# A change to a kernel

A Trainium2 kernel in raw Bass. Each change is traced through the code before it is run; then its result is given, and at the end why.

## The inputs

From the reference program:

~~~python
kernel_name = 'mk_conv_seq_d2_conv_nchw384_r4_236d52'
~~~

The reference program's inputs, by name, type and shape:

~~~text
x: float32 [32, 96, 16, 16]
L0_conv_qkv_w: float32 [96, 288]
L0_conv_qkv_b: float32 [288]
L0_conv_proj_w: float32 [96, 96]
L0_conv_proj_b: float32 [96]
L0_conv_rel_bias: float32 [225, 12]
L0_conv_norm1_g: float32 [96]
L0_conv_norm1_b: float32 [96]
L0_conv_norm2_g: float32 [96]
L0_conv_norm2_b: float32 [96]
L0_conv_fc1_w: float32 [96, 384]
L0_conv_fc1_b: float32 [384]
L0_conv_fc2_w: float32 [384, 96]
L0_conv_fc2_b: float32 [96]
L1_conv_ln_g: float32 [96, 16, 16]
L1_conv_ln_b: float32 [96, 16, 16]
L1_conv_wq_p: float32 [8, 12, 12]
L1_conv_bq_p: float32 [8, 12]
L1_conv_wq_d: float32 [96, 1, 3, 3]
L1_conv_bq_d: float32 [96]
L1_conv_wk_p: float32 [8, 12, 12]
L1_conv_bk_p: float32 [8, 12]
L1_conv_wk_d: float32 [96, 1, 3, 3]
L1_conv_bk_d: float32 [96]
L1_conv_wv_p: float32 [8, 12, 12]
L1_conv_bv_p: float32 [8, 12]
L1_conv_wv_d: float32 [96, 1, 3, 3]
L1_conv_bv_d: float32 [96]
L1_conv_alpha: float32 [8]
L1_conv_w_f: float32 [96, 96]
L1_conv_b_f: float32 [96]
~~~

## The kernel

This version passes the check below. Parts that the changes do not touch are left out, as marked.

~~~python
from contextlib import ExitStack
import numpy as np
import concourse.bass as bass
from concourse import mybir
ALU = mybir.AluOpType
ACT = mybir.ActivationFunctionType
AX_X = mybir.AxisListType.X
F32 = mybir.dt.float32
B, C, H, W = 32, 96, 16, 16
N = H * W
HEADS, HD = 12, 8
WS, SS = 8, 4
WN = WS * WS
GROUP = 4
NG = HEADS // GROUP
PAIRS = 2
HP = HEADS // 2
SC = HEADS * WN
VC = HD + 1
HID = 4 * C
HT = HID // 128
REL = 2 * WS - 1
NH2, HC = 8, 12
HALF_C = C // 2
TILE_HEADS = 4
ROUNDS = NH2 // TILE_HEADS
EPS = 1e-5
SCALE = HD ** -0.5
PADW = W + 2
SIDE = 3
TAPS = SIDE * SIDE
STACK = SIDE * HC + SIDE + 1
PATCH = (H - 1) * PADW + W
CHUNK = 2 * N
# ... lines 35 to 38 left out
def need(engine, semaphore, count):
    if isinstance(count, int) and count <= 0:
        return
    engine.wait_ge(semaphore, count)
def led_image_loop(engine, step):
# ... lines 44 to 47 left out
    image_loop(engine, step, tail=2)
    step(B, B // 2, 0)
def image_loop(engine, step, tail=1, lead=1, between=None, start=0):
    for half in range(lead):
        for par in range(2):
            if half * 2 + par >= start:
                step(half * 2 + par, half, par)
        if between:
            between(half)
    with engine.Fori(lead, B // 2 - tail) as i:
        step(i * 2, i, 0)
        step(i * 2 + 1, i, 1)
    for half in range(B // 2 - tail, B // 2):
        step(half * 2, half, 0)
        step(half * 2 + 1, half, 1)
def real(t):
    return not isinstance(t, int) or 0 <= t < B
def up_to(t):
    return min(t + 1, B) if isinstance(t, int) else t + 1
def past(t):
    return isinstance(t, int) and t >= B
def fill(nc, free, square, count):
    for _ in range(count):
        nc.tensor.matmul(free, square, square, start=True, stop=True, skip_group_check=True)
def is_image(t, other):
    return isinstance(t, int) and t == other
def build(nc, a):
    ctx = ExitStack()
    with ctx:
        def sb(name, shape, dt=F32):
            return ctx.enter_context(nc.sbuf_tensor(name, shape, dt))
        def sem(name):
            return ctx.enter_context(nc.semaphore(name))
        stream = sb("stream", [C, B * N])
        ident = sb("ident", [128, 128])
# ... lines 83 to 89 stand in the diff
            ("final", [C, 128]), ("final_b", [C, 1]), ("alpha", [C, 1]))}
        weights_in = sem("weights_in")
        zeroed_final = sem("zeroed_final")
        with ExitStack() as p1:
            window_attention(nc, p1, a, sem, stream, ident, center, average, w, weights_in, zeroed_final)
# ... lines 95 to 101 stand in the diff
    return ap.rearrange("p (r c) -> p r c", c=width)
def shifted(ap, p):
    rows = grid(ap)
    if p == 0:
        return rows[:, :, SS:SS + WS]
    wrapped = rows[:, :, WS + SS:W]
    return bass.AP(wrapped.tensor, wrapped.offset, [*wrapped.ap[:-1], [-(WS + SS), 2], [1, SS]])
def window_rows(ap, p):
    return ap.rearrange("p (r c) -> p r c", c=WS) if p == 0 else ap.rearrange("p (r b c) -> p r b c", b=2, c=SS)
def weight_loads(a, w):
    def column(name, k=0, n=C):
        return a[name][k * n:(k + 1) * n].rearrange("(c a) -> c a", a=1)
# ... lines 114 to 120 stand in the diff
        (w["ln_b"][:, :], a["L1_conv_ln_b"].rearrange("c h w -> c (h w)")),
        *((w["final"][:, 64 * r:64 * r + HALF_C], a["L1_conv_w_f"][:, r * HALF_C:(r + 1) * HALF_C]) for r in range(2)),
        (w["final_b"][:, :], column("L1_conv_b_f")),
    ]
    loads += [(w["fc1_b"][:, k:k + 1], column("L0_conv_fc1_b", k, 128)) for k in range(HT)]
    for k, n in enumerate("qkv"):
        loads += [
            (w["point"][:, k, :], a[f"L1_conv_w{n}_p"].rearrange("h o c -> (h o) c")),
            (w["point_b"][:, k:k + 1], a[f"L1_conv_b{n}_p"].rearrange("h (c a) -> (h c) a", a=1)),
            (w["taps"][:, k, :], a[f"L1_conv_w{n}_d"].rearrange("c a i j -> c (a i j)")),
            (w["taps_b"][:, k:k + 1], a[f"L1_conv_b{n}_d"].rearrange("(c a) -> c a", a=1)),
        ]
    loads += [(w["alpha"][h * HC:(h + 1) * HC, :],
               a["L1_conv_alpha"][h:h + 1].rearrange("(b a) -> b a", a=1).to_broadcast((HC, 1))) for h in range(NH2)]
    return loads
def window_attention(nc, ctx, a, sem, stream, ident, center, average, w_late, weights_in, zeroed_final):
    def sb(name, shape, dt=F32):
        return ctx.enter_context(nc.sbuf_tensor(name, shape, dt))
    def bank(name, count=1):
        return ctx.enter_context(nc.psum_tensor(name, [128, count, 512], F32))
    head_mask = sb("head_mask", [C, GROUP])
    shift_mask = sb("shift_mask", [128, PAIRS, WN])
    rel_rows = sb("rel_rows", [128, WN, HEADS])
    bias = sb("bias", [128, PAIRS, SC])
# ... lines 145 to 154 left out
    token_stats = sb("token_stats", [128, 2, 6])
    spread = sb("spread", [128, 2, 2])
    log_var = sb("log_var", [128, 2])
    eps = sb("eps", [128, 1])
    rstd = sb("rstd", [128, 2])
    scaled = sb("scaled", [128, 2, C])
    x_now = sb("x_now", [C, 2, N])
    normed = sb("normed", [C, N])
    q_sb = sb("q_sb", [C, N])
    k_blocks = sb("k_blocks", [C, GROUP, N])
# ... lines 165 to 189 left out
    set_up = sem("set_up")
    bias_set = sem("bias_set")
    pe_set = sem("pe_set")
    folded = sem("folded")
# ... lines 194 to 205 left out
    block = ctx.enter_context(nc.Block())
    @block.sync
    def _(sp):
        def column(name):
            return a[name].rearrange("(c a) -> c a", a=1)
        first = ((center[:, :], a["c_center"]), (w_in[:, :], a["L0_conv_qkv_w"]),
# ... lines 212 to 220 left out
        def load(t, par):
            need(sp, s["tokens_ready"], t - 1)
            image = x[bass.ds(t, 1)].rearrange("a c h w -> c (a h w)")
            sp.dma_start(x_now[:, par, 0:N - SS * W], image[:, SS * W:N]).then_inc(x_now_in[par], 16)
            sp.dma_start(x_now[:, par, N - SS * W:N], image[:, 0:SS * W]).then_inc(x_now_in[par], 16)
        def load_stream(t):
# ... lines 227 to 229 left out
            at = t * N
            sp.dma_start(stream[:, at:at + N - SS * W], image[:, SS * W:N]).then_inc(stream_in[par], 16)
            sp.dma_start(stream[:, at + N - SS * W:at + N], image[:, 0:SS * W]).then_inc(stream_in[par], 16)
        load(0, 0)
        sp.dma_start(ident[:, :], a["c_ident"]).then_inc(turning_in, 16)
        for dst, src in first:
            sp.dma_start(dst, src).then_inc(consts_in, 16)
        load(1, 1)
        for dst, src in second:
            sp.dma_start(dst, src).then_inc(second_in, 16)
# ... lines 240 to 243 left out
        sp.wait_ge(zeroed_final, 1)
        for t in range(4, B):
            load(t, t % 2)
            load_stream(t - 2)
            for dst, src in late[2 * (t - 4):2 * (t - 3)]:
                sp.dma_start(dst, src).then_inc(weights_in, 16)
        load_stream(B - 2)
        load_stream(B - 1)
        sp.wait_ge(weights_in, 16 * len(late))
    @block.gpsimd
    def _(pool):
        nc.gpsimd.memset(eps[:, :], EPS).then_inc(zeroed, 1)
        table = a["L0_conv_rel_bias"]
        for upper in range(2):
            for y in range(WS):
                runs = bass.AP(table.tensor, y * REL * HEADS, [[HEADS, WS], [REL * HEADS, WS], [1, WS * HEADS]])
                at = upper * WN + y * WS
# ... lines 261 to 271 left out
        for p in range(PAIRS):
            nc.gpsimd.tensor_tensor(bias[:, p, :].rearrange("p (h m) -> p h m", m=WN),
                                    rel_rows[:, ::-1, :].rearrange("p m h -> p h m"),
                                    shift_mask[:, p, :].unsqueeze(1).to_broadcast((128, HEADS, WN)),
                                    ALU.add).then_inc(bias_set, 1)
# ... lines 277 to 282 left out
        def step(t, half, par):
            subtract_peak(t, 0, par)
            subtract_peak(t, 1, par)
        image_loop(pool, step)
    @block.scalar
    def _(act):
        def inverse_deviation(t):
            act.wait_ge(s["spread_ready"], (t + 1) * 2)
            need(act, s["rstd_ready"], t)
            nc.scalar.activation(log_var[:, :], spread[:, :, 1], ACT.Ln, bias=eps[:, 0:1]).then_inc(s["log_ready"], 1)
            act.wait_ge(s["log_ready"], t + 1)
            need(act, s["scaled_ready"], t * 2)
            nc.scalar.activation(rstd[:, :], log_var[:, :], ACT.Exp, scale=-0.5).then_inc(s["rstd_ready"], 1)
        def scale(t):
            act.wait_ge(s["rstd_ready"], t + 1)
            need(act, s["turned_back"], t)
            for h in range(2):
                nc.scalar.activation(scaled[:, h, :], ps_tokens[:, h, :], ACT.Copy,
                                     scale=rstd[:, h:h + 1]).then_inc(s["scaled_ready"], 1)
        def copy_normed(t):
            act.wait_ge(s["turned_back"], t + 1)
            need(act, s["v_ready"], t)
            for p in range(PAIRS):
                nc.scalar.copy(window_rows(normed[:, p * 2 * WN:(p + 1) * 2 * WN], p),
                               shifted(ps_scaled, p)).then_inc(s["normed_ready"], 1)
# ... lines 308 to 313 left out
        def copy_v(t, par):
# ... lines 315 to 318 left out
            for e in range(2):
                half = slice(64 * e, 64 * e + 64)
# ... lines 321 to 336 left out
        def step(t, half, par):
            if real(t):
                copy_ot(t, 0, par)
            if real(t + 1):
                exponent(t + 1, 0, 1 - par)
            if real(t + 2):
                copy_q(t + 2)
            if real(t + 3):
                inverse_deviation(t + 3)
                scale(t + 3)
            if real(t + 1):
                copy_turned(t + 1, 0)
            if real(t):
                copy_ot(t, 1, par)
            if real(t + 1):
                exponent(t + 1, 1, 1 - par)
            if real(t + 3):
                copy_normed(t + 3)
            if real(t + 2):
                copy_v(t + 2, par)
            if real(t + 1):
                copy_turned(t + 1, 1)
        led_image_loop(act, step)
    @block.vector
    def _(dve):
# ... lines 362 to 365 left out
        def measure(t):
            dve.wait_ge(s["tokens_ready"], t + 1)
            need(dve, s["spread_ready"], t * 2)
            for h in range(2):
                nc.vector.bn_stats(token_stats[:, h, :], ps_tokens[:, h, :]).then_inc(s["stats_ready"], 1)
# ... lines 371 to 409 left out
        def add_residual(t, half, par):
            dve.wait_ge(stream_in[1 - par], half * 32 if par == 0 else (half + 1) * 32)
            dve.wait_ge(s["proj_ready"], t + 1)
            dst = stream[:, bass.ds(t * N, N)]
            nc.vector.scalar_tensor_tensor(out=dst, in0=ps_proj, scalar=b_proj[:, 0:1], in1=dst,
                                           op0=ALU.add, op1=ALU.add).then_inc(s["residual_done"], 1)
        def prepare():
# ... lines 417 to 420 left out
            nc.vector.tensor_tensor(b_k[:, :], ps_out[0:C, 0, 1:2], cols[:, 3:4], ALU.add).then_inc(set_up, 1)
            nc.vector.tensor_tensor(b_v[:, :], ps_out[0:C, 0, 2:3], cols[:, 4:5], ALU.add).then_inc(set_up, 1)
            dve.wait_ge(set_up, 3)
            nc.vector.tensor_scalar(b_q[:, :], b_q[:, :], SCALE, None, ALU.mult).then_inc(set_up, 1)
            dve.wait_ge(folded, 1)
            nc.vector.tensor_copy(w_qkv[:, :], ps_folded).then_inc(centred, 1)
        def step(t, half, par):
            if real(t + 3):
                gather_spread()
            if is_image(t, -3):
                prepare()
            if real(t + 2):
                copy_k(t + 2)
            if real(t):
                weigh_heads(t, 1)
            if real(t - 1):
                add_residual(t - 1, half, par)
            if real(t + 2):
                add_bias(t + 2, 0, par)
                find_peak(t + 2, 0, par)
            if real(t + 1):
                weigh_heads(t + 1, 0)
            if real(t + 2):
                add_bias(t + 2, 1, par)
            if real(t + 4):
                measure(t + 4)
                await_stats(t + 4)
            if real(t + 2):
                find_peak(t + 2, 1, par)
# ... lines 450 to 452 left out
    def _(pe):
        def fold_q_k_v():
            pe.wait_ge(consts_in, 16 * FIRST)
            for k in range(3):
                nc.tensor.matmul(ps_out[0:C, 0, k:k + 1], w_in[:, k * C:(k + 1) * C], cols[:, 1:2],
                                 start=True, stop=True, skip_group_check=True).then_inc(pe_set, 1)
        def fold_v():
            pe.wait_ge(second_in, 16 * SECOND)
            pe.wait_ge(set_up, 4)
            nc.tensor.matmul(ps_out[0:C, 0, 0:1], w_proj[:, :], b_v[:, 0:1], start=True, stop=True).then_inc(pe_set, 1)
        def fold_mean():
            pe.wait_ge(set_up, 1)
            nc.tensor.matmul(ps_folded, center[:, :], w_gained[:, :], start=True, stop=True).then_inc(folded, 1)
        def turn_tokens(t, half, par):
            pe.wait_ge(x_now_in[par], (half + 1) * 32)
            need(pe, s["scaled_ready"], t * 2)
            need(pe, s["normed_ready"], t * PAIRS)
            for h in range(2):
                mm = nc.tensor.transpose(ps_tokens[:, h, :], x_now[:, par, h * 128:(h + 1) * 128], ident[0:C, 0:C])
            mm.then_inc(s["tokens_ready"], 1)
        def turn_back(t):
            pe.wait_ge(s["scaled_ready"], (t + 1) * 2)
            for h in range(2):
                mm = nc.tensor.transpose(ps_scaled[:, h * 128:(h + 1) * 128], scaled[:, h, :], ident[:, :])
            mm.then_inc(s["turned_back"], 1)
        def make_q_and_k(t):
            if is_image(t, 0):
                pe.wait_ge(centred, 1)
            pe.wait_ge(s["normed_ready"], (t + 1) * PAIRS)
            need(pe, s["biased"], t * 2)
            nc.tensor.matmul(ps_q, w_qkv[:, 0:C], normed[:, :], start=True, stop=True,
                             skip_group_check=True).then_inc(s["q_ready"], 1)
            nc.tensor.matmul(ps_k, w_qkv[:, C:2 * C], normed[:, :], start=True, stop=True,
                             skip_group_check=True).then_inc(s["k_ready"], 1)
        def make_v(t):
            need(pe, s["residual_done"], t - 2)
            heads = w_qkv[:, 2 * C:3 * C].rearrange("c (q e d) -> c q e d", e=2, d=HD)
            for window in range(2 * PAIRS):
                for e in range(2):
                    mm = nc.tensor.matmul(ps_v[64 * e:64 * e + 64, window, :, :], normed[:, window * WN:(window + 1) * WN],
                                          heads[:, :, e, :], start=True, stop=True, skip_group_check=True)
            mm.then_inc(s["v_ready"], 1)
        def score(t, p):
# ... lines 496 to 499 left out
            for g in range(NG):
                ch = slice(32 * g, 32 * g + 32)
                for w in range(2):
                    tokens = slice((2 * p + w) * WN, (2 * p + w + 1) * WN)
                    q, k = q_sb[ch, tokens], k_blocks[ch, :, tokens]
                    mm = nc.tensor.matmul(ps_scores[64 * w:64 * w + 64, g, 0:GROUP * WN], q, k, start=True, stop=True,
                                          skip_group_check=True)
            mm.then_inc(s["scores_ready"], 1)
        def turn(t, p, par):
# ... lines 509 to 511 left out
            for q in range(HP):
                mm = nc.tensor.transpose(ps_turned[:, q * 128:(q + 1) * 128],
                                         scores[:, par, p, q * 128:(q + 1) * 128], ident[:, :])
            mm.then_inc(s["turned"], 1)
        def weigh(t, p, par):
            u = t * 2 + p
            if is_image(u, 0):
                pe.wait_ge(set_up, 6)
# ... lines 520 to 522 left out
            for q in range(HP):
                for top in range(2):
                    mm = nc.tensor.matmul(ps_out[64 * top:64 * top + 64, 0, q * 2 * VC:(q + 3) * 2 * VC],
# ... lines 526 to 528 left out
            mm.then_inc(s["pv_ready"], 1)
        def turn_heads(t, p):
            u = t * 2 + p
            pe.wait_ge(s["heads_ready"], u + 1)
            nc.tensor.transpose(ps_ot, heads_out[:, :], ident[:, :]).then_inc(s["ot_ready"], 1)
# ... lines 534 to 539 left out
        def step(t, half, par):
            last = is_image(t, B - 1)
            free = ps_a[0:C, 0, 0:C] if last else ps_probs[0:C, 0, 0:C]
# ... lines 543 to 548 left out
            if last:
                fill(nc, free, blank[:, :], 3)
            if real(t):
                weigh(t, 1, par)
            if last:
                fill(nc, free, blank[:, :], 4)
            if real(t + 1):
                turn(t + 1, 0, 1 - par)
            if is_image(t, -2):
                fill(nc, free, blank[:, :], 10)
            if real(t + 2):
                score(t + 2, 0)
            if is_image(t, -2):
# ... lines 562 to 564 left out
            if last:
                fill(nc, free, blank[:, :], 3)
            if is_image(t, -3):
                fill(nc, free, blank[:, :], 8)
            if real(t + 3):
                turn_back(t + 3)
            if real(t + 2):
                make_v(t + 2)
            if real(t + 1):
                weigh(t + 1, 0, 1 - par)
            if is_image(t, -2):
                fill(nc, free, blank[:, :], 4)
            if real(t + 2):
                score(t + 2, 1)
            if real(t + 4):
                turn_tokens(t + 4, half + 2, par)
            if is_image(t, -3):
                fold_q_k_v()
                fold_mean()
                fill(nc, free, blank[:, :], 6)
            if is_image(t, -2):
                fill(nc, free, blank[:, :], 6)
            if real(t + 1):
                turn(t + 1, 1, 1 - par)
        pe.wait_ge(blanked, 1)
# ... lines 590 to 728 stand in the diff
    for t in range(SLOTS):
        step(t, 0, t)
    with engine.Fori(1, B // SLOTS - 2) as i:
        for slot in range(SLOTS):
            step(i * SLOTS + slot, i, slot)
    for t in range(B - 2 * SLOTS, B):
        step(t, t // SLOTS, t % SLOTS)
def channel_attention(nc, ctx, sem, stream, mixed, stats, ident, average, w, stack_ones, out):
    def sb(name, shape, dt=F32):
        return ctx.enter_context(nc.sbuf_tensor(name, shape, dt))
    def bank(name, count=1):
        return ctx.enter_context(nc.psum_tensor(name, [128, count, 512], F32))
    moments = sb("moments", [C, B, 2])
    mean2 = sb("mean2", [C, B, 2])
    mean = sb("mean", [C, B])
    spread2 = sb("spread2", [C, B, 2])
    log_var = sb("log_var3", [C, B])
    eps = sb("eps3", [C, 1])
    products = sb("products", [C, 3, SIDE, 128])
    conv_w = sb("conv_w", [128, 2, SIDE, TILE_HEADS, 32])
    final_w = sb("final_w", [128, C])
# ... lines 750 to 752 left out
    x_gained = sb("x_gained", [C, N])
    x_pad = sb("x_pad", [C, SLOTS, PADW, PADW])
    x_stack = sb("x_stack", [128, SLOTS, TILE_HEADS, ROWS])
    qk_sb = sb("qk_sb", [128, ROUNDS, N])
    v_sb = sb("v_sb", [128, 2, ROUNDS, N])
    tokens = sb("tokens", [128, 2, ROUNDS, 128])
# ... lines 759 to 763 left out
    av_sb = sb("av_sb", [128, N])
    y_sb = sb("y_sb", [C, 2, N])
    padded_x = nc.dram_tensor("padded_x", (B, C, PADW * PADW), F32, kind="Internal").ap()
    ps_qk_banks = bank("ps_qk", ROUNDS)
    ps_v_banks = bank("ps_v3", ROUNDS)
    ps_qk, ps_v = ps_qk_banks[:, :, 0:N], ps_v_banks[:, :, 0:N]
# ... lines 770 to 772 left out
    ps_av = bank("ps_av")[:, 0, 0:N]
    ps_y_bank = bank("ps_y3")
    ps_y = ps_y_bank[0:C, 0, 0:N]
# ... lines 776 to 801 left out
    def pads_zeroed(engine):
        engine.wait_ge(zeroed, ZEROED)
    def gather(engine, t, lap, slot, half, landed):
        need(engine, s["v_ready"], t - SLOTS + 1)
        engine.wait_ge(written[slot], (lap + 1) * 16)
        image = padded_x[bass.ds(t, 1)]
        for i in range(SIDE):
            rows = bass.AP(image.tensor, image.offset + half * TILE_HEADS * HC * PADW * PADW + i * PADW,
                           [[PADW * PADW, HC], [HC * PADW * PADW, TILE_HEADS], [1, ROWS]])
            engine.dma_start(x_stack[64 * half + i * HC:64 * half + (i + 1) * HC, slot, :, :], rows).then_inc(landed[slot], 16)
    block = ctx.enter_context(nc.Block())
    @block.sync
    def _(sp):
        for half in range(ROUNDS):
            sp.dma_start(x_stack[64 * half + SIDE * HC:64 * half + STACK, :, :, :].rearrange("p b h m -> p (b h) m"),
                         stack_ones[:, 0, 0:1, :].to_broadcast((SIDE + 1, SLOTS * TILE_HEADS, ROWS))).then_inc(ones_in, 16)
        pads_zeroed(sp)
        def write(t, slot):
            sp.wait_ge(s["x_padded"], t + 1)
            sp.dma_start(padded_x[bass.ds(t, 1)].rearrange("a p m -> (a p) m"), x_pad[:, slot, :, :].rearrange("p r c -> p (r c)")).then_inc(written[slot], 16)
        def store(t, par):
            sp.wait_ge(s["y_ready"], t + 1)
            sp.dma_start(out[bass.ds(t, 1)].rearrange("a c h w -> c (a h w)"), y_sb[:, par, :]).then_inc(out_done[par], 16)
# ... lines 825 to 828 left out
        def step(t, lap, slot):
            if not past(t + SLOTS):
                gather(sp, t + SLOTS, lap + 1, slot, 0, stacked_sp)
            if not is_image(t, 0):
                store(t - 1, 1 - slot % 2)
            if not past(t + AHEAD):
                write(t + AHEAD, (slot + AHEAD) % SLOTS)
        lap_loop(sp, step)
        store(B - 1, 1)
        for par in range(2):
            sp.wait_ge(out_done[par], 16 * (B // 2))
    @block.gpsimd
    def _(pool):
        nc.gpsimd.memset(products[:, :, :, :], 0.0).then_inc(products_zeroed, 1)
        nc.gpsimd.memset(conv_w[:, :, :, :, :], 0.0).then_inc(zeroed, 1)
        nc.gpsimd.memset(eps[:, :], EPS).then_inc(zeroed, 1)
        nc.gpsimd.memset(x_pad[:, :, :, :], 0.0).then_inc(zeroed, 1)
        nc.gpsimd.memset(attn[:, :, :], 0.0).then_inc(zeroed, 1)
        nc.gpsimd.memset(own_head[:, :], 0.0).then_inc(zeroed, 1)
        pool.wait_ge(zeroed, 5)
        for k in range(TILE_HEADS):
            nc.gpsimd.memset(own_head[32 * k:32 * k + 32, k:k + 1], 1.0).then_inc(zeroed, 1)
        for t in range(SLOTS):
            gather(pool, t, 0, t, 1, stacked_pool)
        def step(t, lap, slot):
            if not past(t + SLOTS):
                gather(pool, t + SLOTS, lap + 1, slot, 1, stacked_pool)
        lap_loop(pool, step)
    @block.scalar
    def _(act):
# ... lines 859 to 861 left out
        nc.scalar.activation(log_var[:, :], spread2[:, :, 0], ACT.Ln, scale=0.5, bias=eps[:, 0:1]).then_inc(log_set, 1)
        act.wait_ge(log_set, 1)
        nc.scalar.activation(moments[:, :, 0], log_var[:, :], ACT.Exp, scale=-0.5).then_inc(rstd_set, 1)
        act.wait_ge(moments_set, 8)
        act.wait_ge(rstd_set, 1)
        def take_moment(t, par):
            need(act, s["normed"], t - 1)
            nc.scalar.copy(moment[:, par, :], moments[:, bass.ds(t, 1), :].rearrange("p a b -> p (a b)")).then_inc(s["moment_ready"], 1)
        def pad_x(t, lap, slot):
            act.wait_ge(s["normed"], t + 1)
            need(act, written[slot], lap * 16)
            nc.scalar.copy(x_pad[:, slot, 1:H + 1, 1:W + 1], grid(mixed[:, bass.ds(t * N, N)])).then_inc(s["x_padded"], 1)
        def copy_qk(t):
            act.wait_ge(s["qk_ready"], t + 1)
            need(act, s["tok_ready"], t)
            nc.scalar.copy(qk_sb[:, :, :], ps_qk).then_inc(s["qk_copied"], 1)
        def copy_v(t, par):
            act.wait_ge(s["v_ready"], t + 1)
            need(act, s["av_ready"], t - 1)
            nc.scalar.copy(v_sb[:, par, :, :], ps_v).then_inc(s["v_copied"], 1)
        def exponent(t):
            act.wait_ge(s["shifted"], t + 1)
            nc.scalar.activation(logits[:, :, :], logits[:, :, :], ACT.Exp).then_inc(s["exp_ready"], 1)
        def copy_av(t):
            act.wait_ge(s["av_ready"], t + 1)
            need(act, s["final_ready"], t)
            nc.scalar.copy(av_sb[:, :], ps_av).then_inc(s["av_copied"], 1)
# ... lines 889 to 892 left out
        for place, kind in enumerate((1, 0, 2)):
            act.wait_ge(weights_turned, SIDE * (kind + 1))
            for half in range(ROUNDS):
                rows, heads = slice(64 * half, 64 * half + STACK), slice(half * HALF_C, (half + 1) * HALF_C)
# ... lines 897 to 907 left out
        def step(t, lap, slot):
            if not is_image(t, 0):
                copy_av(t - 1)
            if not past(t + 1):
                copy_qk(t + 1)
            exponent(t)
            if not past(t + AHEAD + 1):
                take_moment(t + AHEAD + 1, (slot + AHEAD + 1) % 2)
            if not past(t + 1):
                copy_v(t + 1, 1 - slot % 2)
            if not past(t + AHEAD):
                pad_x(t + AHEAD, lap + (slot + AHEAD) // SLOTS, (slot + AHEAD) % SLOTS)
# ... lines 920 to 922 left out
    def _(dve):
# ... lines 924 to 951 left out
        def copy_tokens(t):
            dve.wait_ge(s["tok_ready"], t + 1)
            need(dve, s["gram_ready"], t)
            nc.vector.tensor_copy(tokens[:, :, :, :], ps_tok).then_inc(s["tok_copied"], 1)
# ... lines 956 to 988 left out
        for k in range(3):
            taps = w["taps"][:, k, :].rearrange("p (i j) -> p j i", i=SIDE)
            for half in range(ROUNDS):
                at = 64 * half
# ... lines 993 to 1005 left out
        def step(t, lap, slot):
            copy_tokens(t)
            if not past(t + AHEAD):
                take_gain(t + AHEAD, (slot + AHEAD) % 2)
            shift_logits(t)
            if not past(t + AHEAD):
                take_offset(t + AHEAD, (slot + AHEAD) % 2)
            normalise(t)
            if not is_image(t, 0):
                finish(t - 1, lap * 2 + (slot // 2 if slot % 2 else slot // 2 - 1), 1 - slot % 2)
# ... lines 1016 to 1018 left out
    def _(pe):
# ... lines 1020 to 1036 left out
        def convolve(t, slot, kind, ps, ready):
            for j in range(SIDE):
                for r in range(ROUNDS):
                    rows = slice(64 * r, 64 * r + STACK)
                    for k in range(TILE_HEADS):
                        mm = nc.tensor.matmul(ps[32 * k:32 * k + 32, r, :], conv_w[rows, kind, j, k, :],
# ... lines 1043 to 1049 left out
        def turn_tokens(t):
            pe.wait_ge(s["qk_copied"], t + 1)
            need(pe, s["tok_copied"], t)
            for n in range(2):
                for r in range(ROUNDS):
                    mm = nc.tensor.transpose(ps_tok[:, n, r, :], qk_sb[:, r, n * 128:(n + 1) * 128], ident[:, :])
            mm.then_inc(s["tok_ready"], 1)
        def gram(t):
            pe.wait_ge(s["tok_copied"], t + 1)
            need(pe, s["shifted"], t)
            for r in range(ROUNDS):
                for n in range(2):
                    for k in range(TILE_HEADS):
                        mm = nc.tensor.matmul(ps_gram[32 * k:32 * k + 32, r, :], tokens[:, n, r, 32 * k:32 * k + 32],
# ... lines 1064 to 1079 left out
        def step(t, lap, slot):
            turn_tokens(t)
            if not past(t + 1):
                await_taps(t + 1, lap + (slot + 1) // SLOTS, (slot + 1) % SLOTS)
            if not is_image(t, 0):
                attend(t - 1, 1 - slot % 2)
            if not past(t + 1):
                convolve(t + 1, (slot + 1) % SLOTS, 0, ps_qk, s["qk_ready"])
                pe.wait_ge(s["v_copied"], t + 1)
            gram(t)
            if not past(t + 1):
                convolve(t + 1, (slot + 1) % SLOTS, 1, ps_v, s["v_ready"])
            if not is_image(t, 0):
                finalise(t - 1)
# ... lines 1094 to 1139 left out
~~~

## The check

Each version is built for the chip and then run in the instruction-level simulator with its race detector on. The run must end, and the outputs must be finite and agree with the reference within bounds. A version can fail by a data race, a semaphore race, a deadlock, NaN or inf, wrong values, a read of memory that it has not written, or a refusal by the build. The simulator fills memory that was never written with NaN and refuses most reads of bytes that still belong to an earlier tile. The race detector takes semaphore waits and drains, with what follows from them, as order. Queue order serves between TensorE's matmuls and transposes, except in the row-tile case below; on another engine it does not order a compute instruction's write after an earlier compute instruction's read, whatever the distance. It also counts as data races, when nothing orders them, two engines on one PSUM bank and 32-partition quadrant, reads included; two matmuls from different row tiles of one tiling mode into one bank and quadrant; and two Pool instructions in which different Q7 cores both read or both write the same 16 partitions, the cores being counted from each operand's start partition. A wait on an engine's compute instruction covers its earlier compute instructions. Most reads of SBUF or PSUM bytes last written under another tensor's name are refused, padding included.

## Change 1, to the kernel above

~~~diff
--- before.py
+++ after.py
@@ -83,7 +83,7 @@
         center = sb("center", [C, C])
         average = sb("average", [C, C])
         w = {name: sb(name, shape) for name, shape in (
-            ("fc1", [C, HID]), ("fc2", [128, HT, C]), ("fc1_b", [128, HT]), ("fc2_b", [C, 1]),
+            ("fc1", [C, HID]), ("fc2", [128, HT, C]), ("fc1_b", [128, HT]), ("fc2_b", [128, C // 32]),
             ("norm2_g", [C, 1]), ("norm2_b", [C, 1]),
             ("ln_g", [C, N]), ("ln_b", [C, N]),
             ("point", [C, 3, HC]), ("point_b", [C, 3]), ("taps", [C, 3, TAPS]), ("taps_b", [C, 3]),
@@ -95,7 +95,7 @@
         mixed = sb("mixed", [C, B * N])
         stats = sb("stats", [C, B, 6])
         with ExitStack() as p2:
-            mlp(nc, p2, sem, stream, mixed, stats, center, average, w)
+            mlp(nc, p2, sem, stream, mixed, stats, ident, center, average, w)
         with ExitStack() as p3:
             channel_attention(nc, p3, sem, stream, mixed, stats, ident, average, w, a["c_stack_ones"], a["out"])
 def grid(ap, width=W):
@@ -114,7 +114,7 @@
     loads = [
         (w["fc1"][:, :], a["L0_conv_fc1_w"]),
         (w["fc2"][:, :, :], a["L0_conv_fc2_w"].rearrange("(k p) c -> p k c", p=128)),
-        (w["fc2_b"][:, :], column("L0_conv_fc2_b")),
+        *((w["fc2_b"][32 * r:32 * r + 32, k:k + 1], column("L0_conv_fc2_b", k, 32)) for r in range(4) for k in range(C // 32)),
         (w["norm2_g"][:, :], column("L0_conv_norm2_g")),
         (w["norm2_b"][:, :], column("L0_conv_norm2_b")),
         (w["ln_g"][:, :], a["L1_conv_ln_g"].rearrange("c h w -> c (h w)")),
@@ -590,139 +590,294 @@
         fill(nc, ps_probs[0:C, 0, 0:C], blank[:, :], 10)
         pe.wait_ge(turning_in, 16)
         led_image_loop(pe, step)
-def chunk_loop(engine, n, step):
-    step(0, 0, 0)
-    step(1, 0, 1)
-    with engine.Fori(1, n // 2 - 1) as i:
-        step(i * 2, i, 0)
-        step(i * 2 + 1, i, 1)
-    step(n - 2, n // 2 - 1, 0)
-    step(n - 1, n // 2 - 1, 1)
-def mlp(nc, ctx, sem, stream, mixed, stats, center, average, w):
-    CHUNKS = B * N // CHUNK
-    HALVES = 2
+def mlp(nc, ctx, sem, stream, mixed, stats, ident, center, average, w):
+    ROWS4 = 4
+    SLICES = C // 32
+    GROUPS = B * N // (CHUNK * ROWS4)
+    BLOCKS = CHUNK // 128
+    IMAGES = ROWS4 * CHUNK // N
+    PARTS = 16 * ROWS4 * SLICES
     def sb(name, shape, dt=F32):
         return ctx.enter_context(nc.sbuf_tensor(name, shape, dt))
-    fc1 = sb("fc1_scaled", [C, HID])
+    fc1_gained = sb("fc1_gained", [C, HID])
+    fc1 = sb("fc1_sliced", [128, SLICES, HID])
     fc1_b = sb("fc1_b_folded", [128, HT])
-    squares = sb("squares2", [C, 2, CHUNK])
-    log_var = sb("log_var2", [C, 2, CHUNK])
-    rstd = sb("rstd2", [C, 2, CHUNK])
-    eps = sb("eps2", [C, 1])
-    hidden = sb("hidden", [128, 2, HT, CHUNK])
-    ps_hidden = ctx.enter_context(nc.psum_tensor("ps_hidden", [128, 2 * HT, CHUNK], F32))
+    token_stats = sb("token_stats2", [128, 2, BLOCKS, 6])
+    spread = sb("spread_mlp", [128, ROWS4, BLOCKS, 2])
+    eps = sb("eps2", [128, 1])
+    log_var = sb("log_var2", [128, ROWS4, BLOCKS])
+    rstd = sb("rstd2", [128, ROWS4, BLOCKS])
+    tokens = sb("tokens2", [128, ROWS4, BLOCKS, C])
+    scaled = sb("scaled2", [128, BLOCKS, SLICES, ROWS4, 32])
+    normed = sb("normed2", [128, SLICES, CHUNK])
+    x_sliced = sb("x_sliced", [128, 2, SLICES, CHUNK])
+    y_sliced = sb("y_sliced", [128, 2, SLICES, CHUNK])
+    hidden = sb("hidden", [128, 2, ROWS4, HT, CHUNK])
+    ps_hidden = ctx.enter_context(nc.psum_tensor("ps_hidden", [128, ROWS4, CHUNK], F32))
     ps_y = ctx.enter_context(nc.psum_tensor("ps_y", [128, 2, CHUNK], F32))
-    ps_centred = ps_y[0:C, :, :]
-    ps_var = ps_hidden[:, 2 * HT - 2:2 * HT, :]
+    ps_turn = ctx.enter_context(nc.psum_tensor("ps_turn", [128, 2, CHUNK], F32))
+    ps_fold = (ps_y[:, 0, 0:HID], ps_y[:, 1, 0:HID], ps_turn[:, 0, 0:HID])
+    ps_fold_b = ps_turn[:, 1, 0:HT]
     eps_set = sem("eps_set")
-    set_up = sem("set_up_mlp")
-    pe_set = sem("pe_set_mlp")
+    gained = sem("gained_mlp")
+    folded = sem("folded_mlp")
+    fold_copied = sem("fold_copied_mlp")
+    bias_set = sem("bias_set_mlp")
+    x_in = [sem("x_in0"), sem("x_in1")]
+    y_out = [sem("y_out0"), sem("y_out1")]
     s = {n: sem(n + "_2") for n in (
-        "centred_ready", "squares_ready", "centred_copied", "var_ready", "log_ready", "rstd_ready", "normed_ready",
-        "hidden_ready", "gelu_ready", "y_ready", "mixed_ready", "stats_ready")}
+        "tokens_ready", "stats_ready", "spread_ready", "tokens_copied", "log_ready", "rstd_ready", "scaled_ready", "turned_ready", "normed_ready",
+        "hidden_ready", "gelu_ready", "y_ready", "mixed_ready", "moments_ready")}
+    def tokens_home(k):
+        return (ps_hidden[:, k, :] if k < ROWS4 else ps_turn[:, k % 2, :])[:, 0:BLOCKS * C].rearrange("p (b c) -> p b c", c=C)
     block = ctx.enter_context(nc.Block())
+    @block.sync
+    def _(sp):
+        def slice_x(g):
+            need(sp, s["mixed_ready"], (g - 1) * SLICES * 2)
+            for c in range(SLICES):
+                for r in range(ROWS4):
+                    at = (g * ROWS4 + r) * CHUNK
+                    sp.dma_start(x_sliced[32 * r:32 * r + 32, g % 2, c, :],
+                                 stream[32 * c:32 * c + 32, at:at + CHUNK]).then_inc(x_in[g % 2], 16)
+        def join_y(g, c):
+            sp.wait_ge(s["mixed_ready"], (g * SLICES + c + 1) * 2)
+            for r in range(ROWS4):
+                at = (g * ROWS4 + r) * CHUNK
+                sp.dma_start(mixed[32 * c:32 * c + 32, at:at + CHUNK],
+                             y_sliced[32 * r:32 * r + 32, g % 2, c, :]).then_inc(y_out[g % 2], 16)
+        slice_x(0)
+        slice_x(1)
+        for g in range(GROUPS):
+            for c in range(SLICES):
+                join_y(g, c)
+            if g + 2 < GROUPS:
+                sp.wait_ge(x_in[g % 2], (g // 2 + 1) * PARTS)
+                slice_x(g + 2)
+    @block.tensor
+    def _(pe):
+        def turn_tokens(k):
+            g, r = k // ROWS4, k % ROWS4
+            if g > 0 and r < 2:
+                pe.wait_ge(s["normed_ready"], g * SLICES)
+            if g > 0 and r > 1:
+                pe.wait_ge(s["tokens_copied"], (g - 1) * ROWS4 + r - 1)
+                pe.wait_ge(s["spread_ready"], (k - 1) * BLOCKS)
+            home = tokens_home(k)
+            for b in range(BLOCKS):
+                at = k * CHUNK + b * 128
+                mm = nc.tensor.transpose(home[:, b, :], stream[:, at:at + 128], ident[0:C, 0:C])
+            mm.then_inc(s["tokens_ready"], 1)
+        def turn_back(g, c):
+            pe.wait_ge(s["scaled_ready"], (g + 1) * ROWS4)
+            if g == 0:
+                pe.wait_ge(fold_copied, SLICES)
+                pe.wait_ge(bias_set, 1)
+            if c == 2:
+                pe.wait_ge(s["normed_ready"], g * SLICES + 1)
+            for b in range(BLOCKS):
+                mm = nc.tensor.transpose(ps_turn[:, c % 2, b * 128:(b + 1) * 128],
+                                         scaled[:, b, c, :, :].rearrange("p r c -> p (r c)"), ident[:, :])
+            mm.then_inc(s["turned_ready"], 1)
+        def up(g, m):
+            need(pe, s["gelu_ready"], (g * HT + m) * ROWS4)
+            for c in range(SLICES):
+                if m == 0:
+                    pe.wait_ge(s["normed_ready"], g * SLICES + c + 1)
+                for r in range(ROWS4):
+                    rows = slice(32 * r, 32 * r + 32)
+                    mm = nc.tensor.matmul(ps_hidden[:, r, :], fc1[rows, c, m * 128:(m + 1) * 128], normed[rows, c, :],
+                                          start=(c == 0), stop=(c == SLICES - 1))
+            mm.then_inc(s["hidden_ready"], 1)
+        def down(g, c):
+            n = g * SLICES + c
+            pe.wait_ge(s["gelu_ready"], (g + 1) * HT * ROWS4)
+            need(pe, s["mixed_ready"], (n - 1) * 2)
+            for h in range(HT):
+                for r in range(ROWS4):
+                    mm = nc.tensor.matmul(ps_y[32 * r:32 * r + 32, n % 2, :], w["fc2"][:, h, 32 * c:32 * c + 32],
+                                          hidden[:, g % 2, r, h, :], start=(h == 0), stop=(h == HT - 1))
+            mm.then_inc(s["y_ready"], 1)
+        for k in range(ROWS4):
+            turn_tokens(k)
+        for h in range(HT):
+            mm = nc.tensor.matmul(ps_fold_b[:, h:h + 1], w["fc1"][:, h * 128:(h + 1) * 128], w["norm2_b"][:, :],
+                                  start=True, stop=True, skip_group_check=True)
+        mm.then_inc(folded, 1)
+        pe.wait_ge(gained, 1)
+        for c in range(SLICES):
+            for r in range(ROWS4):
+                mm = nc.tensor.matmul(ps_fold[c][32 * r:32 * r + 32, :], center[:, 32 * c:32 * c + 32], fc1_gained[:, :],
+                                      start=True, stop=True, skip_group_check=True)
+            mm.then_inc(folded, 1)
+        pe.wait_ge(bias_set, 1)
+        fill(nc, ps_turn[0:C, 1, 0:C], average[:, :], 16)
+        for c in range(SLICES):
+            turn_back(0, c)
+        for g in range(GROUPS):
+            more = g + 1 < GROUPS
+            up(g, 0)
+            if more:
+                turn_tokens((g + 1) * ROWS4)
+            if g > 0:
+                down(g - 1, 0)
+            if more:
+                turn_tokens((g + 1) * ROWS4 + 1)
+            up(g, 1)
+            if more:
+                turn_tokens((g + 1) * ROWS4 + 2)
+                turn_tokens((g + 1) * ROWS4 + 3)
+            if g > 0:
+                down(g - 1, 1)
+            up(g, 2)
+            if g > 0:
+                down(g - 1, 2)
+            if more:
+                for c in range(SLICES):
+                    turn_back(g + 1, c)
+        for c in range(SLICES):
+            down(GROUPS - 1, c)
+        fill(nc, ps_hidden[0:C, 0, 0:C], average[:, :], 10)
     @block.gpsimd
     def _(pool):
         nc.gpsimd.memset(eps[:, :], EPS).then_inc(eps_set, 1)
-    @block.tensor
-    def _(pe):
-        def centre(k, par):
-            need(pe, s["centred_copied"], k - 1)
-            nc.tensor.matmul(ps_centred[:, par, :], center[:, :], stream[:, bass.ds(k * CHUNK, CHUNK)],
-                             start=True, stop=True).then_inc(s["centred_ready"], 1)
-        def spread(k, par):
-            pe.wait_ge(s["squares_ready"], k + 1)
-            need(pe, s["log_ready"], k - 1)
-            nc.tensor.matmul(ps_var[0:C, par, :], average[:, :], squares[:, par, :],
-                             start=True, stop=True).then_inc(s["var_ready"], 1)
-        def normalise_step(k, half, par):
-            if not is_image(k, CHUNKS - 1):
-                centre(k + 1, 1 - par)
-            spread(k, par)
-        centre(0, 0)
-        for h in range(HT):
-            nc.tensor.matmul(ps_var[:, 1, h:h + 1], w["fc1"][:, h * 128:(h + 1) * 128], w["norm2_b"][:, :],
-                             start=True, stop=True, skip_group_check=True).then_inc(pe_set, 1)
-        fill(nc, ps_hidden[0:C, 0, 0:C], average[:, :], 10)
-        pe.wait_ge(set_up, 2)
-        chunk_loop(pe, CHUNKS, normalise_step)
-        def up(k, par):
-            need(pe, s["gelu_ready"], (k - 1) * HT)
-            for h in range(HT):
-                nc.tensor.matmul(ps_hidden[:, par * HT + h, :], fc1[:, h * 128:(h + 1) * 128],
-                                 mixed[:, bass.ds(k * CHUNK, CHUNK)], start=True, stop=True).then_inc(s["hidden_ready"], 1)
-        def down(k, par):
-            need(pe, s["mixed_ready"], (k - 1) * HALVES)
-            for h in range(HT):
-                pe.wait_ge(s["gelu_ready"], k * HT + h + 1)
-                mm = nc.tensor.matmul(ps_y[0:C, par, :], w["fc2"][:, h, :], hidden[:, par, h, :],
-                                      start=(h == 0), stop=(h == HT - 1))
-            mm.then_inc(s["y_ready"], 1)
-        def step(k, half, par):
-            if not is_image(k, CHUNKS - 1):
-                up(k + 1, 1 - par)
-            down(k, par)
-        pe.wait_ge(s["normed_ready"], 1)
-        up(0, 0)
-        pe.wait_ge(s["normed_ready"], CHUNKS)
-        chunk_loop(pe, CHUNKS, step)
-        fill(nc, ps_hidden[0:C, 0, 0:C], average[:, :], 10)
+        def scale(g, r):
+            pool.wait_ge(s["rstd_ready"], ROWS4 + g)
+            pool.wait_ge(s["tokens_copied"], (g - 1) * ROWS4 + r + 1)
+            pool.wait_ge(s["turned_ready"], g * SLICES)
+            nc.gpsimd.tensor_tensor(scaled[:, :, :, r, :], tokens[:, r, :, :].rearrange("p b (s c) -> p b s c", c=32),
+                                    rstd[:, r, :].unsqueeze(2).unsqueeze(2).to_broadcast((128, BLOCKS, SLICES, 32)),
+                                    ALU.mult).then_inc(s["scaled_ready"], 1)
+        for g in range(1, GROUPS):
+            for r in range(ROWS4):
+                scale(g, r)
     @block.scalar
     def _(act):
-        def square(k, par):
-            act.wait_ge(s["centred_ready"], k + 1)
-            need(act, s["var_ready"], k - 1)
-            nc.scalar.activation(squares[:, par, :], ps_centred[:, par, :], ACT.Square).then_inc(s["squares_ready"], 1)
-        def normalise_step(k, half, par):
-            if not is_image(k, CHUNKS - 1):
-                square(k + 1, 1 - par)
-            act.wait_ge(s["var_ready"], k + 1)
-            need(act, s["rstd_ready"], k - 1)
-            nc.scalar.activation(log_var[:, par, :], ps_var[0:C, par, :], ACT.Ln, bias=eps[:, 0:1]).then_inc(s["log_ready"], 1)
-            act.wait_ge(s["log_ready"], k + 1)
-            need(act, s["normed_ready"], k - 1)
-            nc.scalar.activation(rstd[:, par, :], log_var[:, par, :], ACT.Exp, scale=-0.5).then_inc(s["rstd_ready"], 1)
+        def first_scale(r):
+            act.wait_ge(s["spread_ready"], (r + 1) * BLOCKS)
+            nc.scalar.activation(log_var[:, r, :], spread[:, r, :, 1], ACT.Ln, bias=eps[:, 0:1]).then_inc(s["log_ready"], 1)
+            act.wait_ge(s["log_ready"], r + 1)
+            nc.scalar.activation(rstd[:, r, :], log_var[:, r, :], ACT.Exp, scale=-0.5).then_inc(s["rstd_ready"], 1)
+            act.wait_ge(s["rstd_ready"], r + 1)
+            home = tokens_home(r)
+            for b in range(BLOCKS):
+                mm = nc.scalar.activation(scaled[:, b, :, r, :], home[:, b, :].rearrange("p (s c) -> p s c", c=32), ACT.Copy,
+                                          scale=rstd[:, r, b:b + 1])
+            mm.then_inc(s["scaled_ready"], 1)
+        def copy_tokens(k):
+            act.wait_ge(s["tokens_ready"], k + 1)
+            need(act, s["scaled_ready"], k // ROWS4 * ROWS4)
+            nc.scalar.copy(tokens[:, k % ROWS4, :, :], tokens_home(k)).then_inc(s["tokens_copied"], 1)
+        def inverse_deviation(g):
+            nc.scalar.preload_act_table_set("natural_log_exp_and_others")
+            act.wait_ge(s["spread_ready"], (g + 1) * ROWS4 * BLOCKS)
+            act.wait_ge(s["rstd_ready"], ROWS4 + g - 1)
+            nc.scalar.activation(log_var[:, :, :], spread[:, :, :, 1], ACT.Ln, bias=eps[:, 0:1]).then_inc(s["log_ready"], 1)
+            act.wait_ge(s["log_ready"], ROWS4 + g)
+            act.wait_ge(s["scaled_ready"], g * ROWS4)
+            nc.scalar.activation(rstd[:, :, :], log_var[:, :, :], ACT.Exp, scale=-0.5).then_inc(s["rstd_ready"], 1)
+            nc.scalar.preload_act_table_set("gelu_and_others")
+        def gelu(g, m):
+            act.wait_ge(s["hidden_ready"], g * HT + m + 1)
+            need(act, s["y_ready"], (g - 1) * SLICES)
+            for r in range(ROWS4):
+                nc.scalar.activation(hidden[:, g % 2, r, m, :], ps_hidden[:, r, :], ACT.Gelu,
+                                     bias=fc1_b[:, m:m + 1]).then_inc(s["gelu_ready"], 1)
         nc.scalar.preload_act_table_set("natural_log_exp_and_others")
+        for c in range(SLICES):
+            act.wait_ge(folded, c + 2)
+            nc.scalar.copy(fc1[:, c, :], ps_fold[c]).then_inc(fold_copied, 1)
         act.wait_ge(eps_set, 1)
-        square(0, 0)
-        chunk_loop(act, CHUNKS, normalise_step)
-        def step(k, half, par):
-            need(act, s["y_ready"], k - 1)
-            for h in range(HT):
-                act.wait_ge(s["hidden_ready"], k * HT + h + 1)
-                nc.scalar.activation(hidden[:, par, h, :], ps_hidden[:, par * HT + h, :], ACT.Gelu,
-                                     bias=fc1_b[:, h:h + 1]).then_inc(s["gelu_ready"], 1)
+        for r in range(ROWS4):
+            first_scale(r)
         nc.scalar.preload_act_table_set("gelu_and_others")
-        chunk_loop(act, CHUNKS, step)
+        act.wait_ge(bias_set, 1)
+        for g in range(GROUPS):
+            more = g + 1 < GROUPS
+            gelu(g, 0)
+            if more:
+                copy_tokens((g + 1) * ROWS4)
+                copy_tokens((g + 1) * ROWS4 + 1)
+            gelu(g, 1)
+            if more:
+                copy_tokens((g + 1) * ROWS4 + 2)
+                copy_tokens((g + 1) * ROWS4 + 3)
+                inverse_deviation(g + 1)
+            gelu(g, 2)
     @block.vector
     def _(dve):
-        nc.vector.tensor_scalar(fc1[:, :], w["fc1"][:, :], w["norm2_g"][:, 0:1], None, ALU.mult).then_inc(set_up, 1)
-        dve.wait_ge(pe_set, HT)
-        nc.vector.tensor_tensor(fc1_b[:, :], ps_var[:, 1, 0:HT], w["fc1_b"][:, :], ALU.add).then_inc(set_up, 1)
-        def copy_centred(k, par):
-            dve.wait_ge(s["squares_ready"], k + 1)
-            nc.vector.tensor_copy(mixed[:, bass.ds(k * CHUNK, CHUNK)], ps_centred[:, par, :]).then_inc(s["centred_copied"], 1)
-        def normalise_step(k, half, par):
-            if not is_image(k, CHUNKS - 1):
-                copy_centred(k + 1, 1 - par)
-            dve.wait_ge(s["rstd_ready"], k + 1)
-            dve.wait_ge(s["centred_copied"], k + 1)
-            chunk = mixed[:, bass.ds(k * CHUNK, CHUNK)]
-            nc.vector.tensor_tensor(chunk, chunk, rstd[:, par, :], ALU.mult).then_inc(s["normed_ready"], 1)
-        copy_centred(0, 0)
-        chunk_loop(dve, CHUNKS, normalise_step)
-        def step(k, half, par):
-            dve.wait_ge(s["y_ready"], k + 1)
-            def images(ap):
-                return ap.rearrange("p (j n) -> p j n", n=N)
-            y, x, to = images(ps_y[0:C, par, :]), images(stream[:, bass.ds(k * CHUNK, CHUNK)]), images(mixed[:, bass.ds(k * CHUNK, CHUNK)])
+        def measure(k):
+            home = tokens_home(k)
+            dve.wait_ge(s["tokens_ready"], k + 1)
+            need(dve, s["spread_ready"], k * BLOCKS)
+            for b in range(BLOCKS):
+                nc.vector.bn_stats(token_stats[:, k % 2, b, :], home[:, b, :]).then_inc(s["stats_ready"], 1)
+            dve.wait_ge(s["stats_ready"], (k + 1) * BLOCKS)
+            if k // ROWS4 == 1:
+                dve.wait_ge(s["log_ready"], ROWS4)
+            if k // ROWS4 > 1:
+                dve.wait_ge(s["log_ready"], ROWS4 + k // ROWS4 - 1)
+            for b in range(BLOCKS):
+                nc.vector.bn_aggr(spread[:, k % ROWS4, b, :], token_stats[:, k % 2, b, :]).then_inc(s["spread_ready"], 1)
+        def copy_normed(g, c):
+            dve.wait_ge(s["turned_ready"], g * SLICES + c + 1)
+            need(dve, s["hidden_ready"], g * HT)
+            nc.vector.tensor_copy(normed[:, c, :], ps_turn[:, c % 2, :]).then_inc(s["normed_ready"], 1)
+        def images(ap):
+            return ap.rearrange("p (j n) -> p j n", n=N)
+        def add_residual(g, c):
+            n, par = g * SLICES + c, g % 2
+            dve.wait_ge(s["y_ready"], n + 1)
+            dve.wait_ge(x_in[par], (g // 2 + 1) * PARTS)
+            need(dve, y_out[par], g // 2 * PARTS)
+            y, x, to = images(ps_y[:, n % 2, :]), images(x_sliced[:, par, c, :]), images(y_sliced[:, par, c, :])
             for here, there in ((slice(0, N - SS * W), slice(SS * W, N)), (slice(N - SS * W, N), slice(0, SS * W))):
-                nc.vector.scalar_tensor_tensor(out=to[:, :, there], in0=y[:, :, here], scalar=w["fc2_b"][:, 0:1],
+                nc.vector.scalar_tensor_tensor(out=to[:, :, there], in0=y[:, :, here], scalar=w["fc2_b"][:, c:c + 1],
                                                in1=x[:, :, here], op0=ALU.add, op1=ALU.add).then_inc(s["mixed_ready"], 1)
-            dve.wait_ge(s["mixed_ready"], (k + 1) * HALVES)
-            for j in range(2):
-                nc.vector.bn_stats(stats[:, bass.ds(k * 2 + j, 1), :], mixed[:, bass.ds(k * CHUNK + j * N, N)]).then_inc(s["stats_ready"], 1)
-        chunk_loop(dve, CHUNKS, step)
+        def take_moments(g, first, last):
+            dve.wait_ge(y_out[g % 2], (g // 2 + 1) * PARTS)
+            for j in range(g * IMAGES + first, g * IMAGES + last):
+                nc.vector.bn_stats(stats[:, j, :], mixed[:, j * N:(j + 1) * N]).then_inc(s["moments_ready"], 1)
+        nc.vector.tensor_scalar(fc1_gained[:, :], w["fc1"][:, :], w["norm2_g"][:, 0:1], None, ALU.mult).then_inc(gained, 1)
+        for k in range(ROWS4):
+            measure(k)
+            if k == 0:
+                dve.wait_ge(folded, 1)
+                nc.vector.tensor_tensor(fc1_b[:, :], ps_fold_b, w["fc1_b"][:, :], ALU.add).then_inc(bias_set, 1)
+        for c in range(SLICES):
+            copy_normed(0, c)
+        for g in range(GROUPS):
+            more = g + 1 < GROUPS
+            if more:
+                measure((g + 1) * ROWS4)
+            if g > 1:
+                take_moments(g - 2, 0, 3)
+            if more:
+                measure((g + 1) * ROWS4 + 1)
+            if g > 0:
+                add_residual(g - 1, 0)
+            if g > 1:
+                take_moments(g - 2, 3, 4)
+            if more:
+                measure((g + 1) * ROWS4 + 2)
+            if g > 1:
+                take_moments(g - 2, 4, 7)
+            if more:
+                measure((g + 1) * ROWS4 + 3)
+            if g > 0:
+                add_residual(g - 1, 1)
+            if g > 1:
+                take_moments(g - 2, 7, 8)
+            if more:
+                for c in range(SLICES):
+                    copy_normed(g + 1, c)
+            if g > 0:
+                add_residual(g - 1, 2)
+        add_residual(GROUPS - 1, 0)
+        take_moments(GROUPS - 2, 0, 8)
+        add_residual(GROUPS - 1, 1)
+        add_residual(GROUPS - 1, 2)
+        take_moments(GROUPS - 1, 0, 8)
 SLOTS = 4
 AHEAD = 6
 def lap_loop(engine, step):
~~~

### Trace

1. The diff in order:
   - `fc2_b` grows from [96,1] to [128,3].
   - `mlp` gains `ident`.
   - The single `fc2_b` load becomes 4 x 3 = 12 loads of [32,1].
   - `mlp` is rewritten with new SBUF tensors. PSUM becomes `ps_hidden` (4 banks), `ps_y` (2) and `ps_turn` (2). New semaphores include `folded`, `fold_copied`, `x_in`, `y_out`, `tokens_copied` and `moments_ready`.
   - New programs: sync slices `stream` and joins `mixed`; PE runs `turn_tokens`, `turn_back`, `up` and `down`; Pool runs `scale`; ACT runs `first_scale`, `copy_tokens`, `inverse_deviation` and `gelu`; DVE runs `measure`, `copy_normed`, `add_residual` and `take_moments`.
   - Removed: `chunk_loop` and the dynamic loops of the old normalise and MLP passes.

2. Constants: SLICES=3, GROUPS=8192/2048=4, BLOCKS=4, IMAGES=8, PARTS=192, HT=3. PSUM totals 4+2+2=8 banks, which is the whole memory. The large new SBUF items are `hidden` 49152, `x_sliced` and `y_sliced` 12288 each, and `tokens`, `scaled` and `normed` 6144 each. Together with `stream` and `mixed` at 32768 each, that stays tens of KiB below the limit.

3. Do the extra loads still fit the schedule `late[2 * (t - 4):2 * (t - 3)]`? For t=4..31 it takes 56 entries. `weight_loads` goes from 33 to 44. The definition of `late` is left out, but `weight_loads` itself fits. `column(..., k, 32)` gives [32,1] for each `fc2_b` destination, so all 128 rows of three columns are written.

4. Set-up on PE. `turn_tokens(0..3)` writes `ps_hidden` banks 0-3. The bias fold goes to `ps_turn` bank 1 and makes `folded`=1. Three folds go to `ps_y` banks 0 and 1 and `ps_turn` bank 0, making `folded` 2, 3, 4. ACT waits `folded, c + 2`. DVE reads bank 1 after `folded`≥1, and the fill into bank 1 follows `bias_set`. `turn_back(0, c)` waits `fold_copied`≥3 and `scaled_ready`≥4. Each overwrite has its wait.

5. Group 0 normalisation. Could ACT's `first_scale(r)` read `ps_hidden` bank r beside DVE's `bn_stats`? Its first line is `act.wait_ge(s["spread_ready"], (r + 1) * BLOCKS)`. `bn_aggr` follows the DVE wait `stats_ready`≥(r+1)*4, so all four statistics reads of that bank are finished. The two readers are ordered here.

6. Row tiles in `up`. Row tile r writes only `ps_hidden[:, r, :]`, so the four row tiles have four banks; the accumulation over c stays in one row tile. `need(pe, s["gelu_ready"], (g * HT + m) * ROWS4)` frees the banks: 0, 4, 8, then 12 for g=1. For g=0 the chain `normed_ready`←`turned_ready`←`scaled_ready`=4 covers ACT's reads. `down` writes four column tiles of bank n%2 and waits `mixed_ready`≥(n-1)*2, meaning that residual n-2 is complete. Both hold.

7. Later groups' tokens. For g=1, k=4..7, `tokens_home(k)` is `ps_turn[:, k % 2, :]`. PE's `turn_tokens(4)` waits `normed_ready`≥3, so DVE has emptied both banks. `turn_tokens(6)` waits `tokens_copied`≥1 and `spread_ready`≥20, exactly k=4's ACT and DVE readers. PE writes are therefore ordered after both readers.

8. Are the two readers ordered with each other? ACT `copy_tokens(4)` does `act.wait_ge(s["tokens_ready"], 5)` and `need(act, s["scaled_ready"], 4)`, then copies bank 0. DVE `measure(4)` does `dve.wait_ge(s["tokens_ready"], 5)` and `need(dve, s["spread_ready"], 16)`, then runs four `bn_stats` on `home[:, b, :]`, the same bank 0 on all 128 partitions.

9. Could an indirect chain order them? `scaled_ready`=4 comes from `first_scale(3)`, which follows only `spread_ready`=16, the end of `measure(3)`. In `measure(4)` the wait `log_ready`≥4 comes after the statistics and is also a group-0 count. ACT's earlier `gelu(0, 0)` needs `hidden_ready`≥1, which rests on `copy_normed(0, *)`, before `measure(4)`. DVE waits on no `tokens_copied` at all, and ACT first sees a `spread_ready` of this group in `inverse_deviation(1)`, after all four copies. Nothing orders the pair.

10. Does a read beside a read count? The Trainium skill's PSUM page says that ScalarE and VectorE on one bank and quadrant collide, reads against reads included, with no arbitration. The check counts the same thing. The removed mlp had `copy_centred` wait `squares_ready`, so DVE read the bank after ACT; that ordering has no counterpart here. The pattern recurs at k=5..15: k=5 on bank 1 waits `tokens_ready`≥6 on both sides, and k=15 waits 16 on both.

11. Pool and SBUF side. `scale(1, r)` waits `rstd_ready`≥5, `tokens_copied`≥r+1 and `turned_ready`≥3. The last follows ACT's first writes to `scaled`, so both the overwrite and the shared `scaled_ready` are ordered. Operands are SBUF fp32 with three free dims, starting at partition 0 each time.

12. DMA counts. `slice_x(2)` starts after `x_in[0]`≥192 and `mixed_ready`≥6, so reuse of `x_sliced` is ordered. `add_residual(2, 0)` waits `y_out[0]`≥192 before rewriting `y_sliced`. `take_moments(0, ...)` waits 192 before group 2's joins can start, and `take_moments(3, ...)` waits `y_out[1]`≥384. No threshold can be met by a mixture of groups.

13. Is there a deadlock before the finding? In trip g=0 PE runs `up(0,0)`, token turns 4 and 5, then `up(0,1)` on `gelu_ready`≥4. ACT does `gelu(0,0)`, then copies 4 and 5, so turns 6 and 7 proceed. In trip g=1, `down(0,2)` needs `mixed_ready`≥2 from `add_residual(0,0)`, which DVE issues before `copy_normed(2, *)`. At the end, `down(3, c)` needs residuals that DVE still issues. No cycle appears.

14. Forecast: the arithmetic and waits traced elsewhere hold, and the failure expected first is the unordered pair of PSUM readers, ACT `copy_tokens(4)` and DVE `measure(4)` on `ps_turn` bank 0. Both are released by the same PE increment, so the missing order exists on every schedule. A data race through a bank conflict is expected.

Verdict before the run: it fails with a data race (chance of passing: 5 in 100).

### Result

The version failed with a data race.

~~~text
PsumBankConflict: PSUM bank conflict (core 0): DVE READ(ps_turn) and the earlier Activation READ(ps_turn) both use PSUM bank 6, partitions 0-31, and nothing orders them: the earlier instruction is Activation instruction #512 and engine DVE is only synchronized with Activation instructions through #507.
Prior Instruction I-2720 : ACT TensorCopy wait:S[scaled_ready_2]>=4 out=[dt.float32@tokens2_set:[[1536, 128], [1, 384]]] in=[dt.float32@ps_turn_set:[[1024, 128], [1, 384]]]  update:S[tokens_copied_2]++1
Current Instruction I-2895 : DVE BNStats wait:S[spread_ready_2]>=16 out=[dt.float32@token_stats2_set:[[48, 128], [1, 6]]] in=[dt.float32@ps_turn_set:[[1024, 128], [1, 96]]]  update:S[stats_ready_2]++1
~~~

## Trying a fix

Steps 8 and 9 found it. Prior I-2720 is `copy_tokens(4)`, released by `scaled_ready` 4; current I-2895 is the first `bn_stats` of `measure(4)`, after `spread_ready` 16. Bank 6 is `ps_turn` bank 0. DVE is synchronized only through Activation #507, short of #512, so `measure` must wait for `tokens_copied`.

~~~diff
--- before.py
+++ after.py
@@ -811,4 +811,5 @@
             dve.wait_ge(s["tokens_ready"], k + 1)
             need(dve, s["spread_ready"], k * BLOCKS)
+            need(dve, s["tokens_copied"], k - ROWS4 + 1)
             for b in range(BLOCKS):
                 nc.vector.bn_stats(token_stats[:, k % 2, b, :], home[:, b, :]).then_inc(s["stats_ready"], 1)
~~~

For k=4..15 the count runs 1..12, exactly the copy of the same k, so all twelve pairs are ordered; k=0..3 add no wait. Deadlock is the new risk, but `copy_tokens(k)` rests on token turns, earlier gelu and Pool scaling, never on `measure(k)`, and the residuals those need are issued in time. Space is unchanged. A fault hidden by the first, or resting on a left-out line, remains possible. Chance of passing: 87 in 100.

The patched version passed the check.

The run confirms the cure in the simulator; the patched version was not run on a chip. `measure(k)` gives up the overlap with `copy_tokens(k)`, which is the fault, and now also waits for what ACT does before that copy, such as `gelu(0, 0)` before `copy_tokens(4)`. "`measure` must wait for `tokens_copied`" is too strong: `copy_tokens` could instead wait for `stats_ready` (k + 1) * BLOCKS. All twelve tiles share the mended line, and the printed code shows no other place to mend.

## Why change 1 failed

The deciding rule is in the check and in the Trainium skill's PSUM page: two engines on one bank and quadrant collide, reads included. Before the change, the `squares_ready` wait in `copy_centred` put the DVE read after ACT's. A chip would be harmed whenever the reads overlap: the page reports error 1004 and mostly wrong data for colliding ScalarE and VectorE reads.

The trace in hindsight. The forecast was right. Steps 8 and 9 decided it, and step 10 supplied the rule. The last clause of step 9 about `spread_ready` holds only for ACT's own waits. Through PE, `copy_tokens(6)` already follows `spread_ready`≥20, because it waits for `tokens_ready`≥7 and `turn_tokens(6)` waits for that count. This comes after `copy_tokens(4)`, so the pair stays unordered. The patched version keeps every wait traced and adds one, so its pass bears out steps 3, 11 and 12 for the simulator, and shows that the schedule of step 13 still ends with the added wait.

To carry over. When tiles move to a PSUM bank that both ScalarE and VectorE read in the same quadrant, check that one read is ordered after the other's completion, by a wait or a chain of waits; a shared wait on the TensorE producer does not order the two reads.
